# A change to a kernel

A Trainium2 kernel in Tile for eight cores. Each change is traced through the code before it is run; then its result is given, and at the end why.

## The inputs

From the reference program:

~~~python
kernel_name = 'mk_adj_ffn_d1_adj_r2_ceccd5'
~~~

The reference program's inputs, by name, type and shape, before any split over the cores:

~~~text
x: bfloat16 [16, 512, 128]
adj: bfloat16 [16, 512, 512]
L0_gnn_weight: bfloat16 [128, 128]
L0_gnn_bias: bfloat16 [128]
L0_ffn_Wr: bfloat16 [128, 8]
L0_ffn_br: bfloat16 [8]
L0_ffn_ln_g: bfloat16 [8, 128]
L0_ffn_ln_b: bfloat16 [8, 128]
L0_ffn_W1: bfloat16 [8, 128, 512]
L0_ffn_b1: bfloat16 [8, 512]
L0_ffn_W2: bfloat16 [8, 512, 128]
L0_ffn_b2: bfloat16 [8, 128]
~~~

## The kernel

This version passes the check below.

~~~python
import contextlib
import ml_dtypes
import numpy as np
import concourse.bass as bass
import concourse.tile as tile
from concourse import mybir
from concourse.replica_groups import get_cc_xor_peer_info
BF = mybir.dt.bfloat16
F32 = mybir.dt.float32
I32 = mybir.dt.int32
ALU = mybir.AluOpType
ACTF = mybir.ActivationFunctionType
ENG = mybir.EngineType
EPS = 1e-5
E, D, H, NT, NB = 8, 128, 512, 4, 2
MAGIC = 0x5F3759DF
def input_shard_spec():
    ax = ("core_a", "core_b", "hbm")
    return {"x": (ax, None, None), "adj": (ax, None, None)}
def kernel(tc, ins, outs):
    nc = tc.nc
    ins = {k: v[tuple(slice(None) for _ in v.shape)] for k, v in ins.items()}
    x, adj, out = ins["x"], ins["adj"], outs[0][:, :, :]
    c_np = np.zeros((128, 256), dtype=np.float32)
    c_np[:, :128] = np.eye(128)
    c_np[:, 128:] = np.eye(128)
    c_np[127, 128:] = -1.0
    c_np[:, 255] = 0.0
    c_d = nc.inline_tensor(c_np.astype(ml_dtypes.bfloat16), name="const_c")
    with contextlib.ExitStack() as st:
        cp = st.enter_context(tc.sbuf_pool(name="cp", bufs=1))
        wk = st.enter_context(tc.sbuf_pool(name="wk", bufs=2))
        hp = st.enter_context(tc.sbuf_pool(name="hp", bufs=3))
        psX = st.enter_context(tc.psum_pool(name="psX", bufs=1))
        psZ = st.enter_context(tc.psum_pool(name="psZ", bufs=1))
        psH = st.enter_context(tc.psum_pool(name="psH", bufs=2))
        psY = st.enter_context(tc.psum_pool(name="psY", bufs=2))
        def T(name, shape, dt=BF):
            return cp.tile(shape, dt, name=name)
        xA = [T(f"xA{b}", [128, NT, D]) for b in range(NB)]
        adjT = [T(f"adjT{b}", [128, NT, 512]) for b in range(NB)]
        xT = T("xT", [128, 1, NB * 512])
        W, Wr, WT = T("W", [128, D]), T("Wr", [128, E]), T("WT", [128, D])
        cst_c = T("cst_c", [128, 256])
        ident, Mc = cst_c[:, 0:128], cst_c[:, 128:256]
        pack, packT = T("pack", [128, 128]), T("packT", [128, 33])
        selr = T("selr", [128, 128])
        brb = T("brb", [128, E])
        W1, W2 = T("W1", [128, E, H]), T("W2", [128, E, NT, D])
        b1, b2 = T("b1", [E, H]), T("b2", [E, D])
        sel = T("sel", [E, E, 128])
        L, W1f = T("L", [128, E, 128]), T("W1f", [128, E, NT, D])
        wwh, wwl, cst = T("wwh", [128, E]), T("wwl", [128, E]), T("cst", [128, 16], F32)
        ones = T("ones", [128, 128])
        xn0 = [T(f"xn0_{b}", [128, NT, D]) for b in range(NB)]
        xn = [T(f"xn{b}", [128, NT, D]) for b in range(NB)]
        zT = [T(f"zT{b}", [128, 512]) for b in range(NB)]
        xnT = [T(f"xnT{b}", [128, 512]) for b in range(NB)]
        G = [T(f"G{b}", [128, NT, E], F32) for b in range(NB)]
        Gb = [T(f"Gb{b}", [128, NT, E]) for b in range(NB)]
        GT = [T(f"GT{b}", [E, 512]) for b in range(NB)]
        acc = [T(f"acc{b}", [128, NT, D], F32) for b in range(NB)]
        pieces = [(0, 0, 4), (1, 0, 2), (1, 2, 2)]
        fin = [T(f"fin{i}", [128, n, D]) for i, (b, t0, n) in enumerate(pieces)]
        recv = [T(f"recv{i}", [128, 7, n, D]) for i, (b, t0, n) in enumerate(pieces)]
        warm = T("warm", [128, 8], F32)
        V, P, A, PE = nc.vector, nc.gpsimd, nc.scalar, nc.tensor
        man = tc.manual_schedule(engines={ENG.PE, ENG.Activation, ENG.DVE, ENG.Pool, ENG.SP})
        man.__enter__()
        w1v = ins["L0_ffn_W1"].rearrange("e d h -> d e h")
        w2v = ins["L0_ffn_W2"].rearrange("e (p c) d -> p e c d", c=NT)
        nc.sync.dma_start(out=xA[0][:], in_=x[0].rearrange("(t p) d -> p t d", p=128))
        nc.sync.dma_start_transpose(out=adjT[0][:], in_=adj[0])
        nc.sync.dma_start_transpose(out=xT[:], in_=x.rearrange("b n d -> (b n) d"))
        nc.sync.dma_start(out=W1[:, 0:2], in_=w1v[:, 0:2])
        nc.sync.dma_start(out=xA[1][:], in_=x[1].rearrange("(t p) d -> p t d", p=128))
        nc.sync.dma_start(out=W1[:, 2:4], in_=w1v[:, 2:4])
        nc.sync.dma_start(out=W2[:, 0:2], in_=w2v[:, 0:2])
        nc.sync.dma_start_transpose(out=adjT[1][:], in_=adj[1])
        nc.sync.dma_start(out=W1[:, 4:6], in_=w1v[:, 4:6])
        nc.sync.dma_start(out=W2[:, 2:4], in_=w2v[:, 2:4])
        nc.sync.dma_start(out=W1[:, 6:8], in_=w1v[:, 6:8])
        nc.sync.dma_start(out=W2[:, 4:8], in_=w2v[:, 4:8])
        P.memset(pack[:], 0.0)
        nc.scalar.dma_start(out=cst_c[:], in_=c_d[:])
        nc.scalar.dma_start(out=W[:], in_=ins["L0_gnn_weight"][:, :])
        nc.scalar.dma_start(out=Wr[:], in_=ins["L0_ffn_Wr"][:, :])
        P.dma_start(out=pack[0:8], in_=ins["L0_ffn_ln_g"][:, :])
        P.dma_start(out=pack[8:16], in_=ins["L0_ffn_ln_b"][:, :])
        P.dma_start(out=pack[32:33], in_=ins["L0_gnn_bias"][None, :])
        P.dma_start(out=b1[:], in_=ins["L0_ffn_b1"][:, :])
        P.dma_start(out=brb[:], in_=ins["L0_ffn_br"][None, :].broadcast_to([128, E]))
        P.dma_start(out=b2[:], in_=ins["L0_ffn_b2"][:, :])
        V.memset(warm[:], 0.0)
        V.memset(selr[:], 0.0)
        V.memset(selr[32:33], 1.0)
        V.memset(ones[:], 1.0)
        V.memset(sel[:], 0.0)
        for b in range(NB):
            V.memset(xn[b][:, :, 127:128], 1.0)
        A.activation(warm[:], warm[:], ACTF.Gelu)
        def bn(mv, src):
            s6 = wk.tile([128, NT, 6], F32, name="s6")
            for t in range(NT):
                V.bn_stats(s6[:, t], src(t))
                V.bn_aggr(mv[:, t], s6[:, t])
        def newton(y, vv, n):
            nh = wk.tile([128, 8], F32, name="nh")
            ib = wk.tile([128, 8], I32, name="ib")
            s = wk.tile([128, 8], F32, name="ns")
            V.tensor_scalar(ib[:, :n], vv[:, :n].bitcast(I32), 1, None, op0=ALU.logical_shift_right)
            V.tensor_scalar(y[:, :n].bitcast(I32), ib[:, :n], -1, MAGIC, op0=ALU.mult, op1=ALU.add)
            V.tensor_scalar(nh[:, :n], vv[:, :n], -0.5, None, op0=ALU.mult)
            for _ in range(2):
                V.tensor_tensor(s[:, :n], y[:, :n], nh[:, :n], op=ALU.mult)
                V.tensor_tensor(s[:, :n], s[:, :n], y[:, :n], op=ALU.mult)
                V.scalar_tensor_tensor(y[:, :n], s[:, :n], 1.5, y[:, :n], op0=ALU.add, op1=ALU.mult)
        mv1 = [T(f"mv1_{b}", [128, NT, 2], F32) for b in range(NB)]
        mv2 = [T(f"mv2_{b}", [128, NT, 2], F32) for b in range(NB)]
        y1 = [T(f"y1_{b}", [128, 8], F32) for b in range(NB)]
        y2 = [T(f"y2_{b}", [128, 8], F32) for b in range(NB)]
        def ln1_newton(b):
            vv = wk.tile([128, 8], F32, name="vv")
            V.tensor_scalar(vv[:, 0:4], mv1[b][:, :, 1], EPS, None, op0=ALU.add)
            newton(y1[b], vv, 4)
        def ln1_apply(b, eng, ts=range(NT)):
            for t in ts:
                eng.tensor_scalar(xn0[b][:, t], xA[b][:, t], mv1[b][:, t, 0:1], y1[b][:, t : t + 1],
                                  op0=ALU.subtract, op1=ALU.mult)
        def zmm(b):
            zp = psZ.tile([128, 512], F32, name="zp", tag="pz")
            for t in range(NT):
                PE.matmul(zp[:], lhsT=xn0[b][:, t], rhs=adjT[b][:, t, :], start=(t == 0), stop=(t == NT - 1))
            return zp
        def gnn(b):
            zTv = zT[b][:].rearrange("p (q t) -> p t q", t=NT)
            xTv = xT[:, 0, b * 512 : (b + 1) * 512].rearrange("p (q t) -> p t q", t=NT)
            gp = psX.tile([128, NT, D], F32, name="gp")
            lg = psZ.tile([128, NT, E], F32, name="lg", tag="pz")
            PE.matmul(gp[:], lhsT=selr[:], rhs=pack[:].unsqueeze(1).broadcast_to([128, NT, D]), start=True, stop=False, skip_group_check=True)
            for t in range(NT):
                PE.matmul(gp[:, t], lhsT=xTv[:, t], rhs=ident, start=False, stop=False, skip_group_check=True)
                PE.matmul(gp[:, t], lhsT=zTv[:, t], rhs=W[:], start=False, stop=True, skip_group_check=True)
            for t in range(NT):
                PE.matmul(lg[:, t], lhsT=zTv[:, t], rhs=wwh[:], start=True, stop=False)
                PE.matmul(lg[:, t], lhsT=zTv[:, t], rhs=wwl[:], start=False, stop=False)
                PE.matmul(lg[:, t], lhsT=xTv[:, t], rhs=Wr[:], start=False, stop=True)
            return gp, lg
        def ln2_newton(b):
            vv = wk.tile([128, 8], F32, name="vv")
            V.tensor_scalar(vv[:, 0:4], mv2[b][:, :, 1], EPS, None, op0=ALU.add)
            V.tensor_scalar(vv[:, 4:8], mv2[b][:, :, 1], 1.0 + EPS, EPS * EPS, op0=ALU.mult, op1=ALU.add)
            newton(y2[b], vv, 8)
        def ln2_apply(b, gp):
            for t in range(NT):
                V.tensor_scalar(xn[b][:, t, 0:127], gp[:, t, 0:127], mv2[b][:, t, 0:1], y2[b][:, 4 + t : 5 + t],
                                op0=ALU.subtract, op1=ALU.mult)
        def xn_transpose(b):
            tp = psZ.tile([128, 512], BF, name="tp", tag="pz")
            for t in range(NT):
                PE.transpose(tp[:, t * 128 : (t + 1) * 128], xn[b][:, t, :], ident)
            V.tensor_copy(xnT[b][:], tp[:])
        def logits(b, lg):
            rl = wk.tile([128, NT, E], F32, name="rl")
            V.tensor_tensor(rl[:], lg[:], cst[:, 8:16].unsqueeze(1).broadcast_to([128, NT, E]), op=ALU.add)
            return rl
        def routing(b, rl, eng):
            t1 = wk.tile([128, NT, E], F32, name="t1")
            eng.tensor_tensor(t1[:], cst[:, 0:8].unsqueeze(1).broadcast_to([128, NT, E]),
                              mv2[b][:, :, 0:1].broadcast_to([128, NT, E]), op=ALU.mult)
            eng.tensor_tensor(rl[:], rl[:], t1[:], op=ALU.subtract)
            eng.tensor_tensor(rl[:], rl[:], y2[b][:, 0:4].unsqueeze(2).broadcast_to([128, NT, E]), op=ALU.mult)
            eng.tensor_tensor(rl[:], rl[:], brb[:].unsqueeze(1).broadcast_to([128, NT, E]), op=ALU.add)
            m8 = wk.tile([128, NT, 8], F32, name="m8")
            for t in range(NT):
                V.max(m8[:, t], rl[:, t])
            d12 = wk.tile([128, NT], F32, name="d12")
            eng.tensor_tensor(d12[:], m8[:, :, 0], m8[:, :, 1], op=ALU.subtract)
            w12 = wk.tile([128, NT, 2], F32, name="w12")
            A.activation(w12[:, :, 0], d12[:], ACTF.Tanh, scale=0.5)
            A.activation(w12[:, :, 1], d12[:], ACTF.Tanh, scale=-0.5)
            e1 = wk.tile([128, NT, E], F32, name="e1")
            e2 = wk.tile([128, NT, E], F32, name="e2")
            for k, ek in ((0, e1), (1, e2)):
                V.tensor_tensor(ek[:], rl[:], m8[:, :, k : k + 1].broadcast_to([128, NT, E]), op=ALU.is_equal)
            eng.tensor_scalar(w12[:], w12[:], 0.5, 0.5, op0=ALU.mult, op1=ALU.add)
            for k, ek in ((0, e1), (1, e2)):
                eng.tensor_tensor(ek[:], ek[:], w12[:, :, k : k + 1].broadcast_to([128, NT, E]), op=ALU.mult)
            eng.tensor_tensor(G[b][:], e1[:], e2[:], op=ALU.add)
            eng.tensor_copy(Gb[b][:], G[b][:])
        def gate_T(b):
            gtp = psZ.tile([E, 512], BF, name="gtp", tag="pz")
            for t in range(NT):
                PE.transpose(gtp[:, t * 128 : (t + 1) * 128], Gb[b][:, t, :], ident)
            V.tensor_copy(GT[b][:], gtp[:])
        def b2_acc(b, gp):
            for t in range(NT):
                PE.matmul(gp[:, t], lhsT=GT[b][:, t * 128 : (t + 1) * 128], rhs=b2[:], start=False, stop=True,
                          skip_group_check=True)
            A.copy(acc[b][:], gp[:])
        def fold(e):
            ps = psY.tile([128, H], F32, name="fps", tag="py")
            PE.matmul(ps[:], lhsT=L[:, e, :], rhs=W1[:, e, :], start=True, stop=False)
            PE.matmul(ps[:], lhsT=sel[:, e, :], rhs=b1[:], start=False, stop=True)
            A.copy(W1f[:, e].rearrange("p c q -> p q c"), ps[:].rearrange("p (q c) -> p q c", c=NT))
        hs = {}
        def Hs(b, e, g):
            hps = psH.tile([128, NT, 256], F32, name="hps")
            for c in range(NT):
                PE.matmul(hps[:, c], lhsT=W1f[:, e, c], rhs=xnT[b][:, g * 256 : (g + 1) * 256], start=True, stop=True)
            h = hp.tile([128, NT, 256], BF, name="h")
            A.activation(h[:], hps[:], ACTF.Gelu)
            hs[b, e, g] = h
        def Ys(b, e, g):
            h = hs.pop((b, e, g))
            yp = psY.tile([128, 2, D], F32, name="yp", tag="py")
            for t in range(2):
                for c in range(NT):
                    PE.matmul(yp[:, t], lhsT=h[:, c, t * 128 : (t + 1) * 128], rhs=W2[:, e, c],
                              start=(c == 0), stop=(c == NT - 1))
            return yp
        def comb(b, e, g, yp):
            for t in range(2):
                tt = 2 * g + t
                if e == E - 1:
                    dst = fin[0][:, tt] if b == 0 else fin[1 + g][:, t]
                else:
                    dst = acc[b][:, tt]
                V.scalar_tensor_tensor(dst, yp[:, t], G[b][:, tt, e : e + 1], acc[b][:, tt], op0=ALU.mult, op1=ALU.add)
        bn(mv1[0], lambda t: xA[0][:, t])
        ln1_newton(0)
        ln1_apply(0, V)
        pkT = psY.tile([128, 128], BF, name="pkT", tag="py")
        PE.transpose(pkT[:], pack[:], ident)
        A.copy(packT[:], pkT[:, 0:33])
        wtp = psY.tile([128, 128], BF, name="wtp", tag="py")
        PE.transpose(wtp[:], W[:], ident)
        A.copy(WT[:], wtp[:])
        for e in range(0, E, 2):
            P.tensor_tensor(L[:, e : e + 2], Mc.unsqueeze(1).broadcast_to([128, 2, 128]),
                            packT[:, e : e + 2].unsqueeze(2).broadcast_to([128, 2, 128]), op=ALU.mult)
            P.tensor_copy(L[:, e : e + 2, 127], packT[:, 8 + e : 10 + e])
            if e == 0:
                P.tensor_copy(sel[:, :, 127], ident[0:8, 0:8])
        wwp = psY.tile([128, 32], F32, name="wwp", tag="py")
        PE.matmul(wwp[:, 0:8], lhsT=WT[:], rhs=Wr[:], start=True, stop=True)
        PE.matmul(wwp[:, 8:16], lhsT=ones[:], rhs=Wr[:], start=True, stop=True)
        PE.matmul(wwp[:, 16:24], lhsT=packT[:, 32:33].broadcast_to([128, 128]), rhs=Wr[:], start=True, stop=True)
        V.tensor_copy(wwh[:], wwp[:, 0:8])
        V.tensor_tensor(wwl[:], wwp[:, 0:8], wwh[:], op=ALU.subtract)
        V.tensor_copy(cst[:], wwp[:, 8:24])
        zp = zmm(0)
        V.tensor_copy(zT[0][:, 0:256], zp[:, 0:256])
        A.copy(zT[0][:, 256:512], zp[:, 256:512])
        gp, lg = gnn(0)
        bn(mv2[0], lambda t: gp[:, t])
        rl = logits(0, lg)
        ln2_newton(0)
        ln2_apply(0, gp)
        for e in range(3):
            fold(e)
        xn_transpose(0)
        for i in range(3):
            P.memset(recv[i][:].bitcast(F32), 0.0)
        routing(0, rl, V)
        steps = [(0, e, g) for e in range(E) for g in range(2)] + [(1, e, g) for g in range(2) for e in range(E)]
        st1 = {}
        def weave(i):
            if i == 0:
                gate_T(0)
                b2_acc(0, gp)
            if i == 1:
                fold(3)
                bn(mv1[1], lambda t: xA[1][:, t])
            if i == 2:
                ln1_newton(1)
                ln1_apply(1, P)
            if i == 3:
                fold(4)
            if i == 4:
                zp1 = zmm(1)
                A.copy(zT[1][:], zp1[:])
                fold(5)
            if i == 5:
                st1["gp"], st1["lg"] = gnn(1)
            if i == 6:
                st1["rl"] = logits(1, st1["lg"])
                bn(mv2[1], lambda t: st1["gp"][:, t])
                fold(6)
            if i == 7:
                ln2_newton(1)
            if i == 8:
                ln2_apply(1, st1["gp"])
                fold(7)
            if i == 9:
                xn_transpose(1)
                routing(1, st1["rl"], P)
            if i == 12:
                gate_T(1)
                b2_acc(1, st1["gp"])
        n = len(steps)
        Hs(*steps[0])
        for i in range(n):
            if i + 1 < n:
                Hs(*steps[i + 1])
            if i == 0:
                yp = Ys(*steps[i])
                weave(i)
                comb(*steps[i], yp)
            else:
                weave(i)
                yp = Ys(*steps[i])
                comb(*steps[i], yp)
        man.__exit__(None, None, None)
        ov = out.rearrange("(r b) (p t) d -> b p r t d", b=NB, t=NT)
        with tc.collective(replica_groups=[list(range(8))], shared_outs=[r[:] for r in recv], sems=3) as cc:
            for i, (b, t0, nt) in enumerate(pieces):
                for arm in tc.SwitchCoreId([ENG.Pool], n=512):
                    rank = arm.logical % 8
                    if rank != 0:
                        peer = get_cc_xor_peer_info(arm.logical, rank, node_id_4=arm.node_id_4)
                        cc.remote_dma(recv[i][:, rank - 1], fin[i][:], remote_sem=cc.sems[i], pid=peer.peer_pid,
                                      routing_id=peer.peer_routing_id, dma_engine_mask=peer.peer_dma_mask)
                    else:
                        tot = 0
                        cc.wait_entry_barrier(synchronizes=[recv[i][:]])
                        for r in range(1, 8):
                            pr = get_cc_xor_peer_info(arm.logical, r, node_id_4=arm.node_id_4)
                            tot += bin(pr.peer_dma_mask).count("1")
                        cc.wait_inc(cc.sems[i], tot, acquire=[recv[i][:]])
                nc.sync.dma_start(out=ov[b][:, 0, t0 : t0 + nt, :], in_=fin[i][:])
                nc.sync.dma_start(out=ov[b][:, 1:8, t0 : t0 + nt, :].rearrange("p r t d -> p r (t d)"),
                                  in_=recv[i][:].rearrange("p r t d -> p r (t d)"))
~~~

## The check

Each version is built for the chip and then run in the instruction-level simulator with its race detector on. The run must end, and the outputs must be finite and agree with the reference within bounds. A version can fail by a data race, a semaphore race, a deadlock, NaN or inf, wrong values, a read of memory that it has not written, or a refusal by the build. The simulator fills memory that was never written with NaN and refuses most reads of bytes that still belong to an earlier tile. Tile gives a tile its slot at its first write; tiles of one tag take their slots in the order in which the code first writes them, while other ready work may be reordered; a deadlock over slots is found when the kernel is built.

## Change 1, to the kernel above

~~~diff
--- before.py
+++ after.py
@@ -7,13 +7,11 @@
 from concourse.replica_groups import get_cc_xor_peer_info
 BF = mybir.dt.bfloat16
 F32 = mybir.dt.float32
-I32 = mybir.dt.int32
 ALU = mybir.AluOpType
 ACTF = mybir.ActivationFunctionType
 ENG = mybir.EngineType
 EPS = 1e-5
 E, D, H, NT, NB = 8, 128, 512, 4, 2
-MAGIC = 0x5F3759DF
 def input_shard_spec():
     ax = ("core_a", "core_b", "hbm")
     return {"x": (ax, None, None), "adj": (ax, None, None)}
@@ -30,7 +28,7 @@
     with contextlib.ExitStack() as st:
         cp = st.enter_context(tc.sbuf_pool(name="cp", bufs=1))
         wk = st.enter_context(tc.sbuf_pool(name="wk", bufs=2))
-        hp = st.enter_context(tc.sbuf_pool(name="hp", bufs=3))
+        hp = st.enter_context(tc.sbuf_pool(name="hp", bufs=4))
         psX = st.enter_context(tc.psum_pool(name="psX", bufs=1))
         psZ = st.enter_context(tc.psum_pool(name="psZ", bufs=1))
         psH = st.enter_context(tc.psum_pool(name="psH", bufs=2))
@@ -39,7 +37,7 @@
             return cp.tile(shape, dt, name=name)
         xA = [T(f"xA{b}", [128, NT, D]) for b in range(NB)]
         adjT = [T(f"adjT{b}", [128, NT, 512]) for b in range(NB)]
-        xT = T("xT", [128, 1, NB * 512])
+        xT = [T(f"xT{b}", [128, 1, 512]) for b in range(NB)]
         W, Wr, WT = T("W", [128, D]), T("Wr", [128, E]), T("WT", [128, D])
         cst_c = T("cst_c", [128, 256])
         ident, Mc = cst_c[:, 0:128], cst_c[:, 128:256]
@@ -47,14 +45,14 @@
         selr = T("selr", [128, 128])
         brb = T("brb", [128, E])
         W1, W2 = T("W1", [128, E, H]), T("W2", [128, E, NT, D])
-        b1, b2 = T("b1", [E, H]), T("b2", [E, D])
-        sel = T("sel", [E, E, 128])
+        b1z, b2 = T("b1z", [128, E, H]), T("b2", [E, D])
         L, W1f = T("L", [128, E, 128]), T("W1f", [128, E, NT, D])
         wwh, wwl, cst = T("wwh", [128, E]), T("wwl", [128, E]), T("cst", [128, 16], F32)
-        ones = T("ones", [128, 128])
+        ones = T("ones", [128, 512])
+        epst = T("epst", [128, 2], F32)
         xn0 = [T(f"xn0_{b}", [128, NT, D]) for b in range(NB)]
         xn = [T(f"xn{b}", [128, NT, D]) for b in range(NB)]
-        zT = [T(f"zT{b}", [128, 512]) for b in range(NB)]
+        zT = [T(f"zT{b}", [128, NT, 128]) for b in range(NB)]
         xnT = [T(f"xnT{b}", [128, 512]) for b in range(NB)]
         G = [T(f"G{b}", [128, NT, E], F32) for b in range(NB)]
         Gb = [T(f"Gb{b}", [128, NT, E]) for b in range(NB)]
@@ -63,149 +61,136 @@
         pieces = [(0, 0, 4), (1, 0, 2), (1, 2, 2)]
         fin = [T(f"fin{i}", [128, n, D]) for i, (b, t0, n) in enumerate(pieces)]
         recv = [T(f"recv{i}", [128, 7, n, D]) for i, (b, t0, n) in enumerate(pieces)]
-        warm = T("warm", [128, 8], F32)
+        mv1 = [T(f"mv1_{b}", [128, NT, 2], F32) for b in range(NB)]
+        mv2 = [T(f"mv2_{b}", [128, NT, 2], F32) for b in range(NB)]
+        r1 = [T(f"r1_{b}", [128, NT], F32) for b in range(NB)]
+        ru = [T(f"ru_{b}", [128, NT, 2], F32) for b in range(NB)]
         V, P, A, PE = nc.vector, nc.gpsimd, nc.scalar, nc.tensor
         man = tc.manual_schedule(engines={ENG.PE, ENG.Activation, ENG.DVE, ENG.Pool, ENG.SP})
         man.__enter__()
         w1v = ins["L0_ffn_W1"].rearrange("e d h -> d e h")
         w2v = ins["L0_ffn_W2"].rearrange("e (p c) d -> p e c d", c=NT)
         nc.sync.dma_start(out=xA[0][:], in_=x[0].rearrange("(t p) d -> p t d", p=128))
+        nc.sync.dma_start(out=cst_c[:], in_=c_d[:])
         nc.sync.dma_start_transpose(out=adjT[0][:], in_=adj[0])
-        nc.sync.dma_start_transpose(out=xT[:], in_=x.rearrange("b n d -> (b n) d"))
-        nc.sync.dma_start(out=W1[:, 0:2], in_=w1v[:, 0:2])
+        nc.sync.dma_start_transpose(out=xT[0][:], in_=x[0])
+        nc.sync.dma_start(out=W1[:, 0:4], in_=w1v[:, 0:4])
+        nc.sync.dma_start(out=W1[:, 4:8], in_=w1v[:, 4:8])
+        nc.sync.dma_start(out=W2[:, 0:2], in_=w2v[:, 0:2])
         nc.sync.dma_start(out=xA[1][:], in_=x[1].rearrange("(t p) d -> p t d", p=128))
-        nc.sync.dma_start(out=W1[:, 2:4], in_=w1v[:, 2:4])
-        nc.sync.dma_start(out=W2[:, 0:2], in_=w2v[:, 0:2])
         nc.sync.dma_start_transpose(out=adjT[1][:], in_=adj[1])
-        nc.sync.dma_start(out=W1[:, 4:6], in_=w1v[:, 4:6])
-        nc.sync.dma_start(out=W2[:, 2:4], in_=w2v[:, 2:4])
-        nc.sync.dma_start(out=W1[:, 6:8], in_=w1v[:, 6:8])
-        nc.sync.dma_start(out=W2[:, 4:8], in_=w2v[:, 4:8])
-        P.memset(pack[:], 0.0)
-        nc.scalar.dma_start(out=cst_c[:], in_=c_d[:])
+        nc.sync.dma_start_transpose(out=xT[1][:], in_=x[1])
+        nc.sync.dma_start(out=W2[:, 2:8], in_=w2v[:, 2:8])
         nc.scalar.dma_start(out=W[:], in_=ins["L0_gnn_weight"][:, :])
         nc.scalar.dma_start(out=Wr[:], in_=ins["L0_ffn_Wr"][:, :])
+        P.memset(pack[:], 0.0)
         P.dma_start(out=pack[0:8], in_=ins["L0_ffn_ln_g"][:, :])
         P.dma_start(out=pack[8:16], in_=ins["L0_ffn_ln_b"][:, :])
         P.dma_start(out=pack[32:33], in_=ins["L0_gnn_bias"][None, :])
-        P.dma_start(out=b1[:], in_=ins["L0_ffn_b1"][:, :])
         P.dma_start(out=brb[:], in_=ins["L0_ffn_br"][None, :].broadcast_to([128, E]))
         P.dma_start(out=b2[:], in_=ins["L0_ffn_b2"][:, :])
-        V.memset(warm[:], 0.0)
+        V.memset(ones[:], 1.0)
+        V.memset(epst[:, 0:1], EPS)
+        V.memset(epst[:, 1:2], EPS * EPS)
         V.memset(selr[:], 0.0)
         V.memset(selr[32:33], 1.0)
-        V.memset(ones[:], 1.0)
-        V.memset(sel[:], 0.0)
         for b in range(NB):
             V.memset(xn[b][:, :, 127:128], 1.0)
-        A.activation(warm[:], warm[:], ACTF.Gelu)
-        def bn(mv, src):
+        V.memset(b1z[96:128], 0.0)
+        P.dma_start(out=b1z[127:128], in_=ins["L0_ffn_b1"][None, :, :])
+        warm = T("warm", [128, 2], F32)
+        A.activation(warm[:], epst[:], ACTF.Sqrt)
+        def junk(n, cols=512):
+            jp = psY.tile([128, 512], F32, name="jp", tag="py")
+            for _ in range(n):
+                PE.matmul(jp[:, 0:cols], lhsT=ones[:, 0:128], rhs=ones[:, 0:cols], start=True, stop=True)
+        def bn(mv, src, ts):
             s6 = wk.tile([128, NT, 6], F32, name="s6")
-            for t in range(NT):
+            for t in ts:
                 V.bn_stats(s6[:, t], src(t))
+            for t in ts:
                 V.bn_aggr(mv[:, t], s6[:, t])
-        def newton(y, vv, n):
-            nh = wk.tile([128, 8], F32, name="nh")
-            ib = wk.tile([128, 8], I32, name="ib")
-            s = wk.tile([128, 8], F32, name="ns")
-            V.tensor_scalar(ib[:, :n], vv[:, :n].bitcast(I32), 1, None, op0=ALU.logical_shift_right)
-            V.tensor_scalar(y[:, :n].bitcast(I32), ib[:, :n], -1, MAGIC, op0=ALU.mult, op1=ALU.add)
-            V.tensor_scalar(nh[:, :n], vv[:, :n], -0.5, None, op0=ALU.mult)
-            for _ in range(2):
-                V.tensor_tensor(s[:, :n], y[:, :n], nh[:, :n], op=ALU.mult)
-                V.tensor_tensor(s[:, :n], s[:, :n], y[:, :n], op=ALU.mult)
-                V.scalar_tensor_tensor(y[:, :n], s[:, :n], 1.5, y[:, :n], op0=ALU.add, op1=ALU.mult)
-        mv1 = [T(f"mv1_{b}", [128, NT, 2], F32) for b in range(NB)]
-        mv2 = [T(f"mv2_{b}", [128, NT, 2], F32) for b in range(NB)]
-        y1 = [T(f"y1_{b}", [128, 8], F32) for b in range(NB)]
-        y2 = [T(f"y2_{b}", [128, 8], F32) for b in range(NB)]
-        def ln1_newton(b):
-            vv = wk.tile([128, 8], F32, name="vv")
-            V.tensor_scalar(vv[:, 0:4], mv1[b][:, :, 1], EPS, None, op0=ALU.add)
-            newton(y1[b], vv, 4)
         def ln1_apply(b, eng, ts=range(NT)):
             for t in ts:
-                eng.tensor_scalar(xn0[b][:, t], xA[b][:, t], mv1[b][:, t, 0:1], y1[b][:, t : t + 1],
+                eng.tensor_scalar(xn0[b][:, t], xA[b][:, t], mv1[b][:, t, 0:1], r1[b][:, t : t + 1],
                                   op0=ALU.subtract, op1=ALU.mult)
-        def zmm(b):
-            zp = psZ.tile([128, 512], F32, name="zp", tag="pz")
+        def adj_cols(b, m, t0, nt):
+            return adjT[b][:, m, :].rearrange("p (q t) -> p t q", t=NT)[:, t0 : t0 + nt]
+        def x_cols(b):
+            return xT[b][:, 0, :].rearrange("p (q t) -> p t q", t=NT)
+        def gnn_mm(b, gps, t0, nt):
+            xTv = x_cols(b)
+            PE.matmul(gps, lhsT=selr[:], rhs=pack[:].unsqueeze(1).broadcast_to([128, nt, D]), start=True, stop=False,
+                      skip_group_check=True)
+            for t in range(nt):
+                PE.matmul(gps[:, t], lhsT=xTv[:, t0 + t], rhs=ident, start=False, stop=False, skip_group_check=True)
+            for t in range(nt):
+                PE.matmul(gps[:, t], lhsT=zT[b][:, t0 + t], rhs=W[:], start=False, stop=True, skip_group_check=True)
+        def lg_mm(b, lg):
+            xTv = x_cols(b)
             for t in range(NT):
-                PE.matmul(zp[:], lhsT=xn0[b][:, t], rhs=adjT[b][:, t, :], start=(t == 0), stop=(t == NT - 1))
-            return zp
-        def gnn(b):
-            zTv = zT[b][:].rearrange("p (q t) -> p t q", t=NT)
-            xTv = xT[:, 0, b * 512 : (b + 1) * 512].rearrange("p (q t) -> p t q", t=NT)
-            gp = psX.tile([128, NT, D], F32, name="gp")
-            lg = psZ.tile([128, NT, E], F32, name="lg", tag="pz")
-            PE.matmul(gp[:], lhsT=selr[:], rhs=pack[:].unsqueeze(1).broadcast_to([128, NT, D]), start=True, stop=False, skip_group_check=True)
-            for t in range(NT):
-                PE.matmul(gp[:, t], lhsT=xTv[:, t], rhs=ident, start=False, stop=False, skip_group_check=True)
-                PE.matmul(gp[:, t], lhsT=zTv[:, t], rhs=W[:], start=False, stop=True, skip_group_check=True)
-            for t in range(NT):
-                PE.matmul(lg[:, t], lhsT=zTv[:, t], rhs=wwh[:], start=True, stop=False)
-                PE.matmul(lg[:, t], lhsT=zTv[:, t], rhs=wwl[:], start=False, stop=False)
+                PE.matmul(lg[:, t], lhsT=zT[b][:, t], rhs=wwh[:], start=True, stop=False)
+                PE.matmul(lg[:, t], lhsT=zT[b][:, t], rhs=wwl[:], start=False, stop=False)
                 PE.matmul(lg[:, t], lhsT=xTv[:, t], rhs=Wr[:], start=False, stop=True)
-            return gp, lg
-        def ln2_newton(b):
-            vv = wk.tile([128, 8], F32, name="vv")
-            V.tensor_scalar(vv[:, 0:4], mv2[b][:, :, 1], EPS, None, op0=ALU.add)
-            V.tensor_scalar(vv[:, 4:8], mv2[b][:, :, 1], 1.0 + EPS, EPS * EPS, op0=ALU.mult, op1=ALU.add)
-            newton(y2[b], vv, 8)
-        def ln2_apply(b, gp):
-            for t in range(NT):
-                V.tensor_scalar(xn[b][:, t, 0:127], gp[:, t, 0:127], mv2[b][:, t, 0:1], y2[b][:, 4 + t : 5 + t],
+        def ln2_apply(b, src, ts):
+            for t in ts:
+                V.tensor_scalar(xn[b][:, t, 0:127], src(t)[:, 0:127], mv2[b][:, t, 0:1], ru[b][:, t, 1:2],
                                 op0=ALU.subtract, op1=ALU.mult)
-        def xn_transpose(b):
-            tp = psZ.tile([128, 512], BF, name="tp", tag="pz")
-            for t in range(NT):
-                PE.transpose(tp[:, t * 128 : (t + 1) * 128], xn[b][:, t, :], ident)
-            V.tensor_copy(xnT[b][:], tp[:])
-        def logits(b, lg):
-            rl = wk.tile([128, NT, E], F32, name="rl")
-            V.tensor_tensor(rl[:], lg[:], cst[:, 8:16].unsqueeze(1).broadcast_to([128, NT, E]), op=ALU.add)
-            return rl
-        def routing(b, rl, eng):
-            t1 = wk.tile([128, NT, E], F32, name="t1")
-            eng.tensor_tensor(t1[:], cst[:, 0:8].unsqueeze(1).broadcast_to([128, NT, E]),
-                              mv2[b][:, :, 0:1].broadcast_to([128, NT, E]), op=ALU.mult)
-            eng.tensor_tensor(rl[:], rl[:], t1[:], op=ALU.subtract)
-            eng.tensor_tensor(rl[:], rl[:], y2[b][:, 0:4].unsqueeze(2).broadcast_to([128, NT, E]), op=ALU.mult)
-            eng.tensor_tensor(rl[:], rl[:], brb[:].unsqueeze(1).broadcast_to([128, NT, E]), op=ALU.add)
+        def xn_tr(b, tp, ts):
+            for k, t in enumerate(ts):
+                PE.transpose(tp[:, k * 128 : (k + 1) * 128], xn[b][:, t, :], ident)
+        def routing(b, lg):
+            sh = [128, NT, E]
+            rl, t1, rl2, rl3, rl4 = (wk.tile(sh, F32, name=f"rl{k}") for k in range(5))
+            V.tensor_tensor(rl[:], lg[:], cst[:, 8:16].unsqueeze(1).broadcast_to(sh), op=ALU.add)
+            V.tensor_tensor(t1[:], cst[:, 0:8].unsqueeze(1).broadcast_to(sh), mv2[b][:, :, 0:1].broadcast_to(sh), op=ALU.mult)
+            yield
+            V.tensor_tensor(rl2[:], rl[:], t1[:], op=ALU.subtract)
+            yield
+            V.tensor_tensor(rl3[:], rl2[:], ru[b][:, :, 0:1].broadcast_to(sh), op=ALU.mult)
+            yield
+            V.tensor_tensor(rl4[:], rl3[:], brb[:].unsqueeze(1).broadcast_to(sh), op=ALU.add)
+            yield
             m8 = wk.tile([128, NT, 8], F32, name="m8")
             for t in range(NT):
-                V.max(m8[:, t], rl[:, t])
-            d12 = wk.tile([128, NT], F32, name="d12")
-            eng.tensor_tensor(d12[:], m8[:, :, 0], m8[:, :, 1], op=ALU.subtract)
-            w12 = wk.tile([128, NT, 2], F32, name="w12")
-            A.activation(w12[:, :, 0], d12[:], ACTF.Tanh, scale=0.5)
-            A.activation(w12[:, :, 1], d12[:], ACTF.Tanh, scale=-0.5)
-            e1 = wk.tile([128, NT, E], F32, name="e1")
-            e2 = wk.tile([128, NT, E], F32, name="e2")
+                V.max(m8[:, t], rl4[:, t])
+            yield
+            d12, th = wk.tile([128, NT, 1], F32, name="d12"), wk.tile([128, NT, 1], F32, name="th")
+            V.tensor_tensor(d12[:], m8[:, :, 0:1], m8[:, :, 1:2], op=ALU.subtract)
+            A.activation(th[:], d12[:], ACTF.Tanh, scale=0.5)
+            e1, e2, ep, em, g0 = (wk.tile(sh, F32, name=f"e{k}") for k in range(5))
             for k, ek in ((0, e1), (1, e2)):
-                V.tensor_tensor(ek[:], rl[:], m8[:, :, k : k + 1].broadcast_to([128, NT, E]), op=ALU.is_equal)
-            eng.tensor_scalar(w12[:], w12[:], 0.5, 0.5, op0=ALU.mult, op1=ALU.add)
-            for k, ek in ((0, e1), (1, e2)):
-                eng.tensor_tensor(ek[:], ek[:], w12[:, :, k : k + 1].broadcast_to([128, NT, E]), op=ALU.mult)
-            eng.tensor_tensor(G[b][:], e1[:], e2[:], op=ALU.add)
-            eng.tensor_copy(Gb[b][:], G[b][:])
+                V.tensor_tensor(ek[:], rl4[:], m8[:, :, k : k + 1].broadcast_to(sh), op=ALU.is_equal)
+            yield
+            V.tensor_tensor(ep[:], e1[:], e2[:], op=ALU.add)
+            V.tensor_tensor(em[:], e1[:], e2[:], op=ALU.subtract)
+            yield
+            V.tensor_tensor(g0[:], em[:], th[:].broadcast_to(sh), op=ALU.mult)
+            yield
+            g1 = wk.tile(sh, F32, name="g1")
+            V.tensor_tensor(g1[:], g0[:], ep[:], op=ALU.add)
+            yield
+            V.tensor_scalar(G[b][:], g1[:], 0.5, None, op0=ALU.mult)
+            V.tensor_scalar(Gb[b][:], g1[:], 0.5, None, op0=ALU.mult)
         def gate_T(b):
             gtp = psZ.tile([E, 512], BF, name="gtp", tag="pz")
             for t in range(NT):
                 PE.transpose(gtp[:, t * 128 : (t + 1) * 128], Gb[b][:, t, :], ident)
             V.tensor_copy(GT[b][:], gtp[:])
-        def b2_acc(b, gp):
+        def b2_acc(b):
+            b2p = psZ.tile([128, NT, D], F32, name="b2p", tag="pz")
             for t in range(NT):
-                PE.matmul(gp[:, t], lhsT=GT[b][:, t * 128 : (t + 1) * 128], rhs=b2[:], start=False, stop=True,
-                          skip_group_check=True)
-            A.copy(acc[b][:], gp[:])
-        def fold(e):
+                PE.matmul(b2p[:, t], lhsT=GT[b][:, t * 128 : (t + 1) * 128], rhs=b2[:], start=True, stop=True)
+            V.tensor_tensor(acc[b][:], b2p[:], acc[b][:], op=ALU.add)
+        def fold(e, eng):
             ps = psY.tile([128, H], F32, name="fps", tag="py")
-            PE.matmul(ps[:], lhsT=L[:, e, :], rhs=W1[:, e, :], start=True, stop=False)
-            PE.matmul(ps[:], lhsT=sel[:, e, :], rhs=b1[:], start=False, stop=True)
-            A.copy(W1f[:, e].rearrange("p c q -> p q c"), ps[:].rearrange("p (q c) -> p q c", c=NT))
+            PE.matmul(ps[:], lhsT=L[:, e, :], rhs=W1[:, e, :], start=True, stop=True)
+            wf = W1f[:, e].rearrange("p c q -> p q c")
+            (A.copy if eng is A else V.tensor_copy)(wf, ps[:].rearrange("p (q c) -> p q c", c=NT))
+            P.tensor_tensor(wf[96:128], wf[96:128], b1z[96:128, e].rearrange("p (q c) -> p q c", c=NT), op=ALU.add)
         hs = {}
         def Hs(b, e, g):
-            hps = psH.tile([128, NT, 256], F32, name="hps")
+            hps = psH.tile([128, NT, 256], F32, name="hps", tag="ph")
             for c in range(NT):
                 PE.matmul(hps[:, c], lhsT=W1f[:, e, c], rhs=xnT[b][:, g * 256 : (g + 1) * 256], start=True, stop=True)
             h = hp.tile([128, NT, 256], BF, name="h")
@@ -227,90 +212,133 @@
                 else:
                     dst = acc[b][:, tt]
                 V.scalar_tensor_tensor(dst, yp[:, t], G[b][:, tt, e : e + 1], acc[b][:, tt], op0=ALU.mult, op1=ALU.add)
-        bn(mv1[0], lambda t: xA[0][:, t])
-        ln1_newton(0)
+        junk(5)
+        std1 = wk.tile([128, NT], F32, name="std1")
+        bn(mv1[0], lambda t: xA[0][:, t], range(NT))
+        A.activation(std1[:], mv1[0][:, :, 1], ACTF.Sqrt, bias=epst[:, 0:1])
+        V.reciprocal(r1[0][:], std1[:])
         ln1_apply(0, V)
-        pkT = psY.tile([128, 128], BF, name="pkT", tag="py")
+        wwp = psZ.tile([128, 32], F32, name="wwp", tag="pz")
+        wtp = psX.tile([128, 128], BF, name="wtp", tag="px")
+        PE.transpose(wtp[:], W[:], ident)
+        A.copy(WT[:], wtp[:])
+        junk(2)
+        pkT = psX.tile([128, 128], BF, name="pkT", tag="px")
         PE.transpose(pkT[:], pack[:], ident)
         A.copy(packT[:], pkT[:, 0:33])
-        wtp = psY.tile([128, 128], BF, name="wtp", tag="py")
-        PE.transpose(wtp[:], W[:], ident)
-        A.copy(WT[:], wtp[:])
+        PE.matmul(wwp[:, 0:8], lhsT=WT[:], rhs=Wr[:], start=True, stop=True)
+        PE.matmul(wwp[:, 8:16], lhsT=ones[:, 0:128], rhs=Wr[:], start=True, stop=True)
+        PE.matmul(wwp[:, 16:24], lhsT=packT[:, 32:33].broadcast_to([128, 128]), rhs=Wr[:], start=True, stop=True)
         for e in range(0, E, 2):
             P.tensor_tensor(L[:, e : e + 2], Mc.unsqueeze(1).broadcast_to([128, 2, 128]),
                             packT[:, e : e + 2].unsqueeze(2).broadcast_to([128, 2, 128]), op=ALU.mult)
             P.tensor_copy(L[:, e : e + 2, 127], packT[:, 8 + e : 10 + e])
-            if e == 0:
-                P.tensor_copy(sel[:, :, 127], ident[0:8, 0:8])
-        wwp = psY.tile([128, 32], F32, name="wwp", tag="py")
-        PE.matmul(wwp[:, 0:8], lhsT=WT[:], rhs=Wr[:], start=True, stop=True)
-        PE.matmul(wwp[:, 8:16], lhsT=ones[:], rhs=Wr[:], start=True, stop=True)
-        PE.matmul(wwp[:, 16:24], lhsT=packT[:, 32:33].broadcast_to([128, 128]), rhs=Wr[:], start=True, stop=True)
+        junk(2)
         V.tensor_copy(wwh[:], wwp[:, 0:8])
+        V.tensor_copy(cst[:], wwp[:, 8:24])
         V.tensor_tensor(wwl[:], wwp[:, 0:8], wwh[:], op=ALU.subtract)
-        V.tensor_copy(cst[:], wwp[:, 8:24])
-        zp = zmm(0)
-        V.tensor_copy(zT[0][:, 0:256], zp[:, 0:256])
-        A.copy(zT[0][:, 256:512], zp[:, 256:512])
-        gp, lg = gnn(0)
-        bn(mv2[0], lambda t: gp[:, t])
-        rl = logits(0, lg)
-        ln2_newton(0)
-        ln2_apply(0, gp)
-        for e in range(3):
-            fold(e)
-        xn_transpose(0)
+        zp = psH.tile([128, NT, 256], F32, name="zp", tag="ph")
+        for g in range(2):
+            for m in range(NT):
+                PE.matmul(zp[:, 2 * g], lhsT=xn0[0][:, m], rhs=adj_cols(0, m, 2 * g, 2), start=(m == 0), stop=(m == NT - 1))
+        V.tensor_copy(zT[0][:, 0:2], zp[:, 0].rearrange("p (t q) -> p t q", q=128))
+        A.copy(zT[0][:, 2:4], zp[:, 2].rearrange("p (t q) -> p t q", q=128))
+        gp0 = psX.tile([128, NT, D], F32, name="gp", tag="px")
+        gp1 = psZ.tile([128, 2, D], F32, name="gp1", tag="pz")
+        gnn_mm(0, gp0[:, 0:2], 0, 2)
+        gnn_mm(0, gp1[:], 2, 2)
+        gsrc = lambda t: (gp0[:, t] if t < 2 else gp1[:, t - 2])
+        lgt = psH.tile([128, NT, 256], F32, name="lgt", tag="ph")
+        lg0 = lgt[:, 0].rearrange("p (a b) -> p a b", a=32)[:, 0:NT]
+        lg_mm(0, lg0)
+        fold(0, A)
+        fold(1, A)
+        tpb = {}
+        for g in range(2):
+            ts = (2 * g, 2 * g + 1)
+            bn(mv2[0], gsrc, ts)
+            stt = wk.tile([128, 2, 2], F32, name="stt")
+            A.activation(stt[:, :, 0], mv2[0][:, ts[0] : ts[1] + 1, 1], ACTF.Sqrt, bias=epst[:, 0:1])
+            A.activation(stt[:, :, 1], mv2[0][:, ts[0] : ts[1] + 1, 1], ACTF.Sqrt, bias=epst[:, 1:2], scale=1.0 + EPS)
+            tpb[g] = stt
+        A.activation(warm[:], epst[:], ACTF.Gelu)
+        for g in range(2):
+            ts = (2 * g, 2 * g + 1)
+            V.reciprocal(ru[0][:, ts[0] : ts[1] + 1], tpb[g][:])
+            ln2_apply(0, gsrc, ts)
+            if g == 0:
+                fold(2, A)
+            tp = psY.tile([128, 256], BF, name="tp", tag="py")
+            xn_tr(0, tp, ts)
+            V.tensor_copy(xnT[0][:, g * 256 : (g + 1) * 256], tp[:])
+        A.copy(acc[0][:, 0:2], gp0[:, 0:2])
+        A.copy(acc[0][:, 2:4], gp1[:])
+        rt = routing(0, lg0)
+        for _ in rt:
+            pass
+        fold(3, A)
+        steps = [(0, e, g) for ee in (0, 1) for g in range(2) for e in (ee,)]
+        steps = [(0, 0, 0), (0, 1, 0), (0, 0, 1), (0, 1, 1)] + [(0, e, g) for e in range(2, E) for g in range(2)]
+        steps += [(1, e, g) for g in range(2) for e in range(E)]
+        s1 = {}
+        def weave(i):
+            if i == 2:
+                fold(4, A)
+                bn(mv1[1], lambda t: xA[1][:, t], range(NT))
+                P.tensor_scalar(r1[1][:], mv1[1][:, :, 1], EPS, -0.5, op0=ALU.add, op1=ALU.pow)
+                ln1_apply(1, P)
+            if i == 3:
+                gate_T(0)
+            if i == 4:
+                b2_acc(0)
+                fold(5, V)
+            if i == 6:
+                fold(6, A)
+                zp1 = psZ.tile([128, NT, 128], F32, name="zp1", tag="pz")
+                for m in range(NT):
+                    PE.matmul(zp1[:], lhsT=xn0[1][:, m], rhs=adj_cols(1, m, 0, NT), start=(m == 0), stop=(m == NT - 1))
+                A.copy(zT[1][:], zp1[:])
+            if i == 7:
+                fold(7, V)
+                s1["gp"] = psX.tile([128, NT, D], F32, name="gp", tag="px")
+                gnn_mm(1, s1["gp"][:], 0, NT)
+                s1["lg"] = psZ.tile([128, NT, E], F32, name="lg", tag="pz")
+                lg_mm(1, s1["lg"])
+            if i == 8:
+                bn(mv2[1], lambda t: s1["gp"][:, t], range(NT))
+                vv = wk.tile([128, NT, 2], F32, name="vv")
+                P.tensor_scalar(vv[:, :, 1], mv2[1][:, :, 1], 1.0 + EPS, EPS * EPS, op0=ALU.mult, op1=ALU.add)
+                P.tensor_scalar(vv[:, :, 0], mv2[1][:, :, 1], EPS, None, op0=ALU.add)
+                P.tensor_scalar(ru[1][:], vv[:], -0.5, None, op0=ALU.pow)
+                s1["rt"] = routing(1, s1["lg"][:])
+                next(s1["rt"])
+            if i == 10:
+                ln2_apply(1, lambda t: s1["gp"][:, t], range(NT))
+                A.copy(acc[1][:], s1["gp"][:])
+            if i == 11:
+                tp = psZ.tile([128, 512], BF, name="tp1", tag="pz")
+                xn_tr(1, tp, range(NT))
+                V.tensor_copy(xnT[1][:], tp[:])
+            if i >= 11 and i < 16:
+                next(s1["rt"], None)
+            if i == 15:
+                for _ in s1["rt"]:
+                    pass
+            if i == 18:
+                gate_T(1)
+            if i == 19:
+                b2_acc(1)
+        n = len(steps)
+        Hs(*steps[0])
+        Hs(*steps[1])
+        for i in range(n):
+            if i + 2 < n:
+                Hs(*steps[i + 2])
+            yp = Ys(*steps[i])
+            comb(*steps[i], yp)
+            weave(i)
         for i in range(3):
             P.memset(recv[i][:].bitcast(F32), 0.0)
-        routing(0, rl, V)
-        steps = [(0, e, g) for e in range(E) for g in range(2)] + [(1, e, g) for g in range(2) for e in range(E)]
-        st1 = {}
-        def weave(i):
-            if i == 0:
-                gate_T(0)
-                b2_acc(0, gp)
-            if i == 1:
-                fold(3)
-                bn(mv1[1], lambda t: xA[1][:, t])
-            if i == 2:
-                ln1_newton(1)
-                ln1_apply(1, P)
-            if i == 3:
-                fold(4)
-            if i == 4:
-                zp1 = zmm(1)
-                A.copy(zT[1][:], zp1[:])
-                fold(5)
-            if i == 5:
-                st1["gp"], st1["lg"] = gnn(1)
-            if i == 6:
-                st1["rl"] = logits(1, st1["lg"])
-                bn(mv2[1], lambda t: st1["gp"][:, t])
-                fold(6)
-            if i == 7:
-                ln2_newton(1)
-            if i == 8:
-                ln2_apply(1, st1["gp"])
-                fold(7)
-            if i == 9:
-                xn_transpose(1)
-                routing(1, st1["rl"], P)
-            if i == 12:
-                gate_T(1)
-                b2_acc(1, st1["gp"])
-        n = len(steps)
-        Hs(*steps[0])
-        for i in range(n):
-            if i + 1 < n:
-                Hs(*steps[i + 1])
-            if i == 0:
-                yp = Ys(*steps[i])
-                weave(i)
-                comb(*steps[i], yp)
-            else:
-                weave(i)
-                yp = Ys(*steps[i])
-                comb(*steps[i], yp)
         man.__exit__(None, None, None)
         ov = out.rearrange("(r b) (p t) d -> b p r t d", b=NB, t=NT)
         with tc.collective(replica_groups=[list(range(8))], shared_outs=[r[:] for r in recv], sems=3) as cc:
~~~

### Trace

1. Diff, in order.
- `I32`, `MAGIC` go; `hp` has 4 bufs.
- `xT` splits per batch. `b1`/`sel` become `b1z` [128,8,512]. `ones` widens to 512, `epst` is new, and `zT` is [128,4,128].
- `mv1`, `mv2` move up, and `r1`, `ru` replace `y1`, `y2`.
- The sync loads are reordered; `b1z` gets a memset and a Pool DMA.
- `junk` is new (tag py). `bn` takes a tile range. Newton is replaced by Sqrt plus reciprocal (batch 0) and `ALU.pow` on Pool (batch 1).
- `routing` is a generator. `b2_acc` uses its own pz tile. `fold` adds `b1z` on Pool.
- The prologue puts `zp` and `lgt` in tag ph, the gnn output in `gp0` (px) and `gp1` (pz).
- Steps are reordered, Hs runs two ahead, `weave` is rearranged, and the `recv` memsets move to the end.

2. Names. Does any surviving line use `I32`, `MAGIC`, `y2`, `sel` or `b1`? The users (`newton`, `ln2_newton`, the old `fold` and the sel copy among them) are all removed or rewritten. `warm` is now declared before its activation, with shape [128,2] matching `epst[:]`.

3. PSUM banks. psX 1, psZ 1, psY 2. `hps`, `zp`, `lgt` are each [128,4,256] fp32 = 4 KiB = two banks, with 2 bufs: 4. Total 8, exactly the 8 banks the Trainium skill gives.

4. Tag pz, one slot. First writes: `wwp`, `gp1`, `gtp` (i=3), `b2p` (4), `zp1` (6), `lg` (7), `tp1` (11), `gtp` (18), `b2p` (19). Last readers: `wwl` subtract, `A.copy(acc[0][:, 2:4], gp1[:])`, the GT copy, the acc add, `A.copy(zT[1][:], zp1[:])`. Is `lg` held by the suspended generator when `tp1` needs the slot? Its only read is the first routing line, run by `next(s1["rt"])` at i=8, before the first yield. Every release precedes the next first write.

5. Tag px: `wtp`, `pkT`, `gp0`, `gp`. `gp0` is last read by `A.copy(acc[0][:, 0:2], ...)` before the loop; `gp` comes at i=7. Closed.

6. Tag ph, two slots: `zp`, `lgt`, hps0, hps1. hps0 waits for both zT copies. hps1 waits for the `rl` add on `lg0`, which on DVE follows only the LN2 work and the xnT copies. Do those need PE work later than hps1? They need the transposes, issued before. No cycle.

7. Tag py, two slots: three `jp`, fps0, fps1, fps2, tp0, tp1, fps3, yp0. `jp` is never read, so it is released after its writes. tp1 needs a free slot: tp0's, after DVE's copy, or fps2's, after its copy on ACT behind four Sqrts and one Gelu. The second Sqrt pair needs `bn` for g=1, which DVE has before either reciprocal. fps3 needs the other of these two slots, or tp1's after DVE's copy. In the loop, `Ys(i)` and `comb` finish before `weave` folds. The order is consistent on PE, ACT and DVE.

8. b1 fold. Who writes `b1z[96:128]`? `V.memset(b1z[96:128], 0.0)`, then the DMA to row 127 with shape [1,8,512] on both sides. The only read is `b1z[96:128, e]`. W1f[p,c,q] receives h = 4q+c and the `b1z` view is "p (q c) -> p q c", so indices match. Row 127 of xnT is 1, so b1 lands on the bias row as before. Pool touches SBUF only, with both inputs starting at 96. Tile orders the in-place add between the copy and Hs.

9. zmm(0). g=0, m=0 writes `zp[:, 0]` with start; m=1..3 add; g=1 writes `zp[:, 2]`, byte 2048, the next bank. So the start flag of g=1 does not clear g=0's bits. The rhs has free dims 2×128, the output 256 flat: 256 elements each. Would the matmul builder refuse the unequal rank? Neither the printed lines nor the Trainium skill state such a rule; element order agrees, so this remains a small open risk. Columns are (t q), and `zT[0][:, 0:2]` reads them by that rearrangement.

10. gnn_mm. `gp0[:, 0:2]` and `gp1[:]` lie in separate banks, each opened by one start matmul covering both tiles; the x and zW matmuls add with start=False. `gsrc` for t=2 reads `gp1[:, 0]`: right. `lg0` is [128,4,8] in one bank; each t finishes its three matmuls before the next start, so cleared bits hurt no open sum.

11. LN. `bn` on (0,1) then (2,3) writes and reads matching s6 entries. stt[...,0] = sqrt(var+EPS), stt[...,1] = sqrt(var(1+EPS)+EPS²); `ru` holds the reciprocals. Routing uses index 0 and `ln2_apply` index 1, the former roles of y2[0:4] and y2[4:8]. The two `stt` tiles fit bufs=2. `epst` is wholly written before the bias reads. For b=1 `vv` is written in both columns, then pow -0.5. Is pow legal on Pool? The Trainium skill does not say; the operands are SBUF fp32, and values are positive.

12. Routing values. G = 0.5((e1+e2) + tanh(d/2)(e1−e2)), so e1 has weight (1+tanh)/2 and e2 (1−tanh)/2, as before. `rl` has one PSUM input. Tile names are distinct, so five `rl` and five `e` tiles do not compete for slots.

13. Generator timing for b=1. There are nine yields: one at i=8, then i=11..15 reach yield 6, and the drain at 15 writes G[1]. The first b=1 step is index 16, so comb(16) finds it. acc[1] is written at i=10. xnT[1] is written at i=11, while Hs(16) is issued at i=14.

14. W1f timing. Hs(j) is issued at i=j−2 before weave. e=4 (j=8) at i=6, fold at 2; e=5 at 8, fold at 4; e=6 at 10, fold at 6; e=7 at 12, fold at 7. Folds 0 to 3 precede the loop. At most three h tiles are live against 4 bufs.

15. acc. `b2_acc(0)` at i=4 follows comb(4) and adds to acc; the first `fin` write is at i=14. `b2_acc(1)` at 19 precedes comb(23), the first e=7 step of b=1. No sum misses b2. `GT[1]` comes from i=18.

16. recv. The memsets now run last on Pool. Can a peer's data arrive first and be zeroed? `shared_outs=[r[:] for r in recv]` names these buffers, and the memsets precede the collective in the code. Transposes all remain on sync, one stream.

17. Forecast. No cycle, unwritten read or lost sum was found. The riskiest new access is the reuse of the single pz slot by `tp1` while routing(1) is suspended; the early read of `lg` at i=8 closes it. What remains is builder acceptance of pow on Pool and of the flat zp output. A pass is expected.

Verdict before the run: it passes the check (chance of passing: 77 in 100).

### Result

The version was refused by the build.

~~~text
AssertionError: tensor_scalar on nc.gpsimd: op0=add and op1=pow must each be one of bypass, add, subtract, mult, max, min, is_equal, is_gt, is_ge, is_le, is_lt, the Pool engine's TENSOR_SCALAR op set (neuron-cc: NCC_IXCG966 "Instruction engine check failed (Pool)"; a bit-vector op pair is a Vector-engine-only form there, NCC_IBIR766). not_equal and the bit-vector ops run on nc.vector.tensor_scalar; divide, pow, mod and abs_max on neither engine's tensor_scalar
~~~

## Trying a fix

Step 11 left the legality of `pow` on Pool open, and step 17 still forecast a pass. The message refuses a `tensor_scalar` on nc.gpsimd with op0=add and op1=pow. That pair stands in one line, the write of `r1[1]` in `weave(2)`, which the change put in place of `ln1_newton(1)`. `add` is in the listed Pool set and `pow` is not. The write of `ru[1]` in `weave(8)` makes the same slip with op0=pow. Moving either line to DVE would not help, since the message rules `pow` out on both engines' `tensor_scalar`. The repair must supply (var+EPS)^-0.5, and for `ru[1]` both columns of `vv` to the power -0.5, by legal instructions. Batch 0 of the change already uses a `Sqrt` activation and `V.reciprocal`, so batch 1 takes that form. The two Pool lines that fill `vv` use only mult and add and stay.

~~~diff
--- before.py
+++ after.py
@@ -286,5 +286,7 @@
                 fold(4, A)
                 bn(mv1[1], lambda t: xA[1][:, t], range(NT))
-                P.tensor_scalar(r1[1][:], mv1[1][:, :, 1], EPS, -0.5, op0=ALU.add, op1=ALU.pow)
+                sd = wk.tile([128, NT], F32, name="std1")
+                A.activation(sd[:], mv1[1][:, :, 1], ACTF.Sqrt, bias=epst[:, 0:1])
+                V.reciprocal(r1[1][:], sd[:])
                 ln1_apply(1, P)
             if i == 3:
@@ -310,5 +312,7 @@
                 P.tensor_scalar(vv[:, :, 1], mv2[1][:, :, 1], 1.0 + EPS, EPS * EPS, op0=ALU.mult, op1=ALU.add)
                 P.tensor_scalar(vv[:, :, 0], mv2[1][:, :, 1], EPS, None, op0=ALU.add)
-                P.tensor_scalar(ru[1][:], vv[:], -0.5, None, op0=ALU.pow)
+                sv = wk.tile([128, NT, 2], F32, name="sv")
+                A.activation(sv[:], vv[:], ACTF.Sqrt)
+                V.reciprocal(ru[1][:], sv[:])
                 s1["rt"] = routing(1, s1["lg"][:])
                 next(s1["rt"])
~~~

No `pow` is left, and both new pairs repeat forms of batch 0. `std1` gets a second tile in two slots and `sv` adds 32 bytes of data per slot. Each ACT step follows its DVE or Pool producer and precedes its reciprocal in the code, so no cycle arises. `Sqrt` now falls between Gelus, which costs table loads but not values. The refusal came at `weave(2)`, so the prologue calls were likely accepted; later calls and the whole run remain the risk. Chance of passing: 84 in 100.

The patched version passed the check.

The run confirms that the build accepts batch 1's `Sqrt` and `V.reciprocal` lines and that the outputs stay within bounds; the patched version was not run on a chip. The patch cures the fault for the check. It gives up the part of the change that took batch 1's roots on Pool, which now pass through ACT and DVE. The two hunks were tested together only, and no `ALU.pow` is left to mend.

## Why change 1 failed

The case is decided by the build's rule that both ops of a Pool `tensor_scalar` must belong to that instruction's own set, and the rule comes from the message itself. Before the change `newton` formed these roots on `V` from a shift, mult, add and two refinement rounds. The Pool `tensor_scalar` calls then used subtract, mult and add, so no line asked either engine for a power.

On a chip. The build refuses this version, so no program exists and nothing reaches a chip.

The trace in hindsight. Step 11 went wrong. It asked "Is pow legal on Pool?" and answered with "the operands are SBUF fp32, and values are positive". Operand memory, dtype and sign say nothing about whether an op belongs to an engine's `tensor_scalar` set, so the question stayed open while the verdict treated it as a small risk. The step looked at the `pow` on `vv`; the `r1` line, which comes first, was not quoted in any step.

The code printed the signal: both calls pass `ALU.pow` to `P.tensor_scalar`, one as `op1` and one as `op0`, while the other Pool `tensor_scalar` calls use subtract, mult or add.

Step 17 did name `pow` as unsettled. Its other open item, the flat `zp[:, 2 * g]` output of step 9, stands unchanged in the patched version, which the build and the simulator accepted.

To carry over. When a change brings an ALU op to a Pool `tensor_scalar`, check both op0 and op1 against that instruction's own op set; operands in SBUF with a suitable dtype and sign do not make the op legal. By the message, `pow` is refused there and on the Vector engine's `tensor_scalar` too.
